# A change to a kernel

A Trainium2 kernel in Tile. Each change is traced through the code before it is run; then its result is given, and at the end why.

## The inputs

The reference program's inputs, by name, type and shape:

~~~text
L0_attn_x: float32 [1, 2048, 512]
L0_attn_w_qkv: float32 [1536, 512]
L0_attn_b_qkv: float32 [1536]
L0_attn_w_out: float32 [512, 512]
L0_attn_b_out: float32 [512]
L0_ffn_gate_W_packed: int32 [4096, 256]
L0_ffn_gate_scales: float32 [4096, 16]
L0_ffn_up_W_packed: int32 [4096, 256]
L0_ffn_up_scales: float32 [4096, 16]
L0_ffn_down_W_packed: int32 [512, 2048]
L0_ffn_down_scales: float32 [512, 128]
~~~

## The kernel

This version passes the check below. Parts that the changes do not touch are left out, as marked.

~~~python
import math
from contextlib import ExitStack
import concourse.bass as bass
import concourse.tile as tile
from concourse import mybir
from concourse.masks import make_identity
from concourse._compat import with_exitstack
F32 = mybir.dt.float32
F16 = mybir.dt.float16
BF16 = mybir.dt.bfloat16
U32 = mybir.dt.uint32
I32 = mybir.dt.int32
AF = mybir.ActivationFunctionType
ALU = mybir.AluOpType
AX = mybir.AxisListType
P = 128
S = 2048
D = 512
H = 16
HD = 32
NT = S // P
NB = S // 512
NG = 8
NPAIR = H // 2
NQ = H // 4
EPS = 1e-5
STARTS = (0, 4, 12, 24)
MASKED = -1e30
@with_exitstack
def macaron_kernel(ctx: ExitStack, tc: tile.TileContext, x, packed, scales, wqk, bqk, wv, bv, wo, bo, out):
    nc = tc.nc
    PSUM = bass.MemoryType.PSUM
    const = ctx.enter_context(tc.tile_pool(name="const", bufs=1))
    res = ctx.enter_context(tc.tile_pool(name="res", bufs=1))
    small = ctx.enter_context(tc.tile_pool(name="small", bufs=2))
    store = ctx.enter_context(tc.tile_pool(name="store", bufs=1, space=bass.MemoryType.DRAM))
    ps_one = ctx.enter_context(tc.tile_pool(name="ps_one", bufs=7, space=PSUM))
    ps_acc = ctx.enter_context(tc.tile_pool(name="ps_acc", bufs=1, space=PSUM))
    xpair = [res.tile([P, 2, D], F32, tag=f"x{t}", name=f"x{t}") for t in range(NT // 2)]
    xs = [xpair[t // 2][:, t % 2, :] for t in range(NT)]
    def load_x(tb):
        for t in range(4 * tb, 4 * tb + 4):
            nc.sync.dma_start(out=xs[t], in_=x[t * P : (t + 1) * P, :])
    load_x(0)
    ident = const.tile([P, P], F32, tag="ident", name="ident")
    make_identity(nc, ident)
    eps = const.tile([P, 1], F32, tag="eps", name="eps")
    nc.gpsimd.memset(eps, EPS)
    ones_b = const.tile([P, P], BF16, tag="ones_b", name="ones_b")
    nc.gpsimd.memset(ones_b, 1.0)
    identb = const.tile([P, P], BF16, tag="identb", name="identb")
    make_identity(nc, identb)
    mask_f = const.tile([P, P], F32, tag="mask_f", name="mask_f")
    nc.gpsimd.memset(mask_f, 0.0)
    nc.gpsimd.affine_select(
        out=mask_f, in_=mask_f, compare_op=ALU.is_ge, fill=MASKED, base=0, pattern=[[-1, P]], channel_multiplier=1
    )
    mask_b = const.tile([P, P], BF16, tag="mask_b", name="mask_b")
    nc.gpsimd.tensor_copy(mask_b, mask_f)
    def norm_steps(phase, tb, t_out, temp, on_act=False):
        nm = f"{phase}_{tb}"
        mv = small.tile([P, 4, 2], F32, tag="mv", name=f"mv_{nm}")
        rstd = small.tile([P, 4], F32, tag="rstd", name=f"rstd_{nm}")
        nbias = small.tile([P, 4], F32, tag="nbias", name=f"nbias_{nm}")
        def moments(i):
            st = small.tile([P, 6], F32, tag="st", name=f"st_{nm}_{i}")
            nc.vector.bn_stats(out=st, in_=xs[4 * tb + i])
            nc.vector.bn_aggr(out=mv[:, i, :], in_=st)
        def stats(i):
            moments(i)
            moments(i + 1)
            if i == 2:
                nc.scalar.activation(rstd, mv[:, :, 1], AF.Sqrt, bias=eps)
                nc.vector.reciprocal(rstd, rstd)
                if on_act:
                    nc.vector.scalar_tensor_tensor(nbias, mv[:, :, 0], -1.0, rstd, ALU.mult, ALU.mult)
        xn = [None] * 4
        def normalize(i):
            xn[i] = temp(f"xn_{nm}_{i}")
            if on_act:
                nc.scalar.activation(xn[i], xs[4 * tb + i], AF.Identity, bias=nbias[:, i : i + 1], scale=rstd[:, i : i + 1])
            else:
                nc.vector.tensor_scalar(
                    xn[i], xs[4 * tb + i], mv[:, i, 0:1], rstd[:, i : i + 1], ALU.subtract, ALU.mult
                )
        def transpose(i):
            xnv = xn[i].rearrange("t (jc p b) -> t jc b p", jc=2, b=2)
            pt = ps_one.tile([P, 4, P], F32, tag="one", name=f"pt_{nm}_{i}")
            for k in range(4):
                nc.tensor.transpose(pt[:, k, :], xnv[:, k // 2, k % 2, :], ident)
            nc.scalar.copy(t_out[:, :, i * P : (i + 1) * P], pt)
        steps = [lambda i=i: stats(i) for i in (0, 2)]
        for i in range(5):
            if i < 4:
                steps.append(lambda i=i: normalize(i))
            if i > 0:
                steps.append(lambda i=i: transpose(i - 1))
        return steps
    def x_transposed(phase, tb):
        return res.tile([P, 4, 512], F32, tag=f"xT{tb}", name=f"xT_{phase}_{tb}")
    kept = {}
    def ffn(phase, finish, behind, ready=()):
        with tc.tile_pool(name=f"w{phase}", bufs=1) as wp, tc.tile_pool(name=f"dq{phase}", bufs=1) as dq, tc.tile_pool(
            name=f"act{phase}", bufs=1
        ) as ap:
            def load_codes(m, g, h):
                nm = f"{phase}_{m}_{g}_{h}"
                pk = dq.tile([P, 512], I32, tag="pk", name=f"pk_{nm}", bufs=2)
                sc = dq.tile([P, 512], F32, tag="sc", name=f"sc_{nm}", bufs=2)
                if m < 2:
                    cols = slice(256 * h, 256 * h + 256)
                    nc.sync.dma_start(out=pk.rearrange("p (c n) -> p c n", c=2), in_=packed[m][g][:, :, cols])
                    for c in range(2):
                        nc.sync.dma_start(
                            out=sc[:, bass.ts(c, 256)],
                            in_=scales[m][g, c][:, cols].unsqueeze(1).to_broadcast([8, 16, 256]),
                        )
                else:
                    nc.sync.dma_start(out=pk, in_=packed[m][g][:, h, :])
                    nc.sync.dma_start(out=sc, in_=scales[m][g, h].unsqueeze(1).to_broadcast([8, 16, 512]))
                return pk, sc
            def dequant_steps(m, g, h, pk, sc, dest):
                nm = f"{phase}_{m}_{g}_{h}"
                w = pk.bitcast(U32)
                mag = dq.tile([P, 512], U32, tag="mag", name=f"mag_{nm}")
                val = dq.tile([P, 512, 2], F16, tag="val", name=f"val_{nm}")
                f16 = mag.bitcast(F16)
                v16 = val.rearrange("p n b -> p (n b)")
                v32 = v16.bitcast(U32)
                tsc, stt = nc.vector.tensor_scalar, nc.vector.scalar_tensor_tensor
                def scaled(b):
                    o, v, s = dest(b), val[:, :, b], sc
                    if m < 2:
                        v, s = [t.rearrange("p (i n) -> p i n", i=4) for t in (v, s)]
                    else:
                        v, s = [t.rearrange("p (h n) -> p h n", h=2) for t in (v, s)]
                    stt(o, v, 0.25, s, ALU.mult, ALU.mult)
                return [
                    lambda: tsc(mag, w, 9, 0x0E00, ALU.logical_shift_left, ALU.bitwise_and),
                    lambda: stt(mag, w, 21, mag, ALU.logical_shift_left, ALU.bitwise_or),
# ... lines 141 to 143 left out
                    lambda: tsc(v16, f16, 2.0, -4.0, ALU.mult, ALU.add),
                    lambda: nc.vector.tensor_tensor(v16, f16, v16, ALU.min),
                    lambda: stt(v32, w, 0x80008000, v32, ALU.bitwise_and, ALU.bitwise_or),
                    lambda: scaled(0),
                    lambda: scaled(1),
                ]
            def keep(key, w):
                kept[key] = store.tile(list(w.shape), F32, tag=f"kept_{key}", name=f"kept_{key}")
                nc.sync.dma_start(out=kept[key], in_=w)
            class Rows:
                def __init__(self, g, h):
                    self.w = wp.tile([P, 2, 7, 2, P], F32, tag="w", name=f"w_{phase}_{g}_{h}", bufs=2)
                    self.g, self.h = g, h
                    self.codes = [None, None]
                    if phase == 2:
                        nc.sync.dma_start(out=self.w, in_=kept[g, h])
                def load(self, m):
                    self.codes[m] = load_codes(m, self.g, self.h)
                def steps(self, m):
                    w = self.w[:, m]
                    a11, a21, a12, a22, s3, s2, s4 = [w[:, i] for i in range(7)]
                    eng = nc.gpsimd
                    return dequant_steps(
                        m, self.g, self.h, *self.codes[m],
                        lambda b: w[:, :4, b, :],
                    ) + [
                        lambda: eng.tensor_tensor(s3, a11, a21, ALU.subtract),
                        lambda: eng.tensor_tensor(a21, a21, a22, ALU.add),
                        lambda: eng.tensor_tensor(s2, a21, a11, ALU.subtract),
                        lambda: eng.tensor_tensor(s4, a12, s2, ALU.subtract),
                    ]
                def keep(self):
                    keep((self.g, self.h), self.w)
                def factors(self, m):
                    a11, s1, a12, a22, s3, s2, s4 = [self.w[:, m, i] for i in range(7)]
                    return [None, a11, a12, s4, a22, s1, s2, s3]
            xT, xsum = {}, {}
            def token_sums(tp, eng):
                b1, b2 = xT[2 * tp], xT[2 * tp + 1]
                t = xsum[tp] = wp.tile([P, 3, 2, 512], F32, tag=f"xsum{tp}", name=f"xsum_{phase}_{tp}")
                b11, b21, b12, b22 = b1[:, 0:2, :], b1[:, 2:4, :], b2[:, 0:2, :], b2[:, 2:4, :]
                t3, t2, t4 = [t[:, i] for i in range(3)]
                return [
                    lambda: eng.tensor_tensor(t3, b22, b12, ALU.subtract),
                    lambda: eng.tensor_tensor(b12, b12, b11, ALU.subtract),
                    lambda: eng.tensor_tensor(t2, b22, b12, ALU.subtract),
                    lambda: eng.tensor_tensor(t4, b21, t2, ALU.subtract),
                ]
            def token_factors(tp):
                b1, b2, t = xT[2 * tp], xT[2 * tp + 1], xsum[tp]
                b11, b21, t1, b22 = b1[:, 0:2, :], b1[:, 2:4, :], b2[:, 0:2, :], b2[:, 2:4, :]
                t3, t2, t4 = [t[:, i] for i in range(3)]
                return [None, b11, b21, b22, t4, t1, t2, t3]
            background = []
            def pump(n):
                for _ in range(min(n, len(background))):
                    background.pop(0)()
            def product(ps, a, b):
                for j in range(2):
                    nc.tensor.matmul(ps, lhsT=a[:, j, :], rhs=b[:, j, :], start=(j == 0), stop=(j == 1))
            stt, tt = nc.vector.scalar_tensor_tensor, nc.vector.tensor_tensor
            ORDER = (1, 2, 6, 7, 5, 4, 3)
            def slot(g, rows, tp, sums, fill, rate):
                b = token_factors(tp)
                inter = [
                    ap.tile(
                        [P, 2, 512], F32, tag=f"i{rows.h}_{tb}" if rows.h == 0 else f"i1_{tb % 2}",
                        name=f"inter_{phase}_{g}_{rows.h}_{tb}",
                    )
                    for tb in (2 * tp, 2 * tp + 1)
                ]
                gate = {}
                def gelu(cell, c):
                    nc.scalar.activation(c, c, AF.Gelu_apprx_tanh)
                    gate[cell] = c
                def gated(cell, c):
                    tt(inter[cell % 10 - 1][:, cell // 10 - 1, :], gate[cell], c, ALU.mult)
                for m, done in ((0, gelu), (1, gated)):
                    a = rows.factors(m)
                    nm = f"{phase}_{g}_{rows.h}_{tp}"
                    names = ("pg", "pu")
                    def temp(k, bufs=2):
                        return ap.tile([P, 512], F32, tag=k, name=f"{k}_{m}_{nm}", bufs=bufs)
                    for i in ORDER:
                        ps = ps_one.tile([P, 512], F32, tag="one", name=f"{names[m]}{i}_{nm}")
                        product(ps, a[i], b[i])
                        if i == 1:
                            u2 = temp("u2", 1)
                            nc.scalar.copy(u2, ps)
                        elif i == 2:
                            c11 = temp("c11")
                            tt(c11, ps, u2, ALU.add)
                            done(11, c11)
                        elif i == 6:
                            tt(u2, ps, u2, ALU.add)
                        elif i == 7:
                            u3 = temp("u3")
                            tt(u3, ps, u2, ALU.add)
                        elif i == 5:
                            u4 = temp("u4")
                            nc.scalar.copy(u4, ps)
                            c22 = temp("c22")
                            tt(c22, ps, u3, ALU.add)
                            nc.gpsimd.tensor_tensor(u4, u4, u2, ALU.add)
                            done(22, c22)
                        elif i == 4:
                            tt(u3, ps, u3, ALU.add)
                            done(21, u3)
                        else:
                            tt(u4, ps, u4, ALU.add)
                            done(12, u4)
                        pump(rate)
                        if sums:
                            sums.pop(0)()
                        if fill:
                            fill.pop(0)()
                return inter
            def down_pieces(g, tp, wd, inter):
                (i0a, i0b), (i1a, i1b) = inter
                s = ap.tile([P, 3, 2, 512], F32, tag="s", name=f"s_{phase}_{g}_{tp}")
                s3, s2, s4 = [s[:, i] for i in range(3)]
                eng, parts = (nc.gpsimd, 2) if phase == 1 else (nc.vector, 1)
                sums = []
                for q in range(parts):
                    cols = bass.ts(q, 512 // parts)
                    a11, a21, a12, a22, d3, d2, d4 = [t[:, :, cols] for t in (i0a, i0b, i1a, i1b, s3, s2, s4)]
                    sums += [
                        lambda o=d3, x=a11, y=a21: eng.tensor_tensor(o, x, y, ALU.subtract),
                        lambda o=a21, x=a21, y=a22: eng.tensor_tensor(o, x, y, ALU.add),
                        lambda o=d2, x=a21, y=a11: eng.tensor_tensor(o, x, y, ALU.subtract),
                        lambda o=d4, x=a12, y=d2: eng.tensor_tensor(o, x, y, ALU.subtract),
                    ]
                a = [None, i0a, i1a, s4, i1b, i0b, s2, s3]
                b11, t1, b21, b22, t3, t2, t4 = [wd[:, i] for i in range(7)]
                b = [None, b11, b21, b22, t4, t1, t2, t3]
                u = {}
                def piece(i, q):
                    nm = f"{phase}_{g}_{tp}_{q}"
                    ps = ps_one.tile([P, 2, 256], F32, tag="one", name=f"po{i}_{nm}")
                    for j in range(2):
                        for k in range(2):
                            nc.tensor.matmul(
                                ps[:, j, :], lhsT=a[i][:, k, bass.ts(2 * q + j, P)], rhs=b[i][:, k, :],
                                start=(k == 0), stop=(k == 1),
                            )
                    x1, x2 = xpair[4 * tp + q], xpair[4 * tp + 2 + q]
                    x11, x12, x21, x22 = [x_[:, :, h : h + 256] for x_ in (x1, x2) for h in (0, 256)]
                    def from_bank(dst, other):
                        stt(dst, ps, 0.5, other, ALU.mult, ALU.add)
                    def add(dst, other):
                        nc.gpsimd.tensor_tensor(dst, dst, other, ALU.add)
                    def copied(key, bufs):
                        u[key, q] = ap.tile([P, 2, 256], F32, tag=f"d{key}", name=f"d{key}_{nm}", bufs=bufs)
                        nc.scalar.mul(u[key, q], ps, 0.5)
                    if i == 1:
                        copied(2, 2)
                    elif i == 2:
                        from_bank(x11, x11)
                        add(x11, u[2, q])
                    elif i == 4:
                        from_bank(x21, x21)
                    elif i == 6:
                        from_bank(u[2, q], u[2, q])
                    elif i == 5:
                        copied(4, 1)
                        from_bank(x22, x22)
                        add(u[4, q], u[2, q])
                    elif i == 7:
                        from_bank(u[2, q], u[2, q])
                        add(x21, u[2, q])
                        add(x22, u[2, q])
                    else:
                        from_bank(u[4, q], u[4, q])
                        add(x12, u[4, q])
                        if g == NG - 1:
                            for t0 in (8 * tp + 2 * q, 8 * tp + 4 + 2 * q):
                                for t in (t0, t0 + 1):
                                    finish(t)
                order = [(i, q) for q in range(2) for i in (1, 2, 4)] + [(i, q) for q in range(2) for i in (6, 5, 7, 3)]
                return sums, [lambda i=i, q=q: piece(i, q) for i, q in order]
            def down_steps(wd, g):
                steps = []
                for c in range(2):
                    steps += dequant_steps(2, g, c, *load_codes(2, g, c), lambda b, c=c: wd[:, 2 * c : 2 * c + 2, b, :])
                b11, b12, b21, b22, t3, t2, t4 = [wd[:, i] for i in range(7)]
                eng = nc.gpsimd
                return steps + [
                    lambda: eng.tensor_tensor(t3, b22, b12, ALU.subtract),
                    lambda: eng.tensor_tensor(b12, b12, b11, ALU.subtract),
                    lambda: eng.tensor_tensor(t2, b22, b12, ALU.subtract),
                    lambda: eng.tensor_tensor(t4, b21, t2, ALU.subtract),
                ]
            def run(steps):
                for f in steps:
                    f()
            def normed(nm):
                return ap.tile([P, D], F32, tag="u3", name=nm, bufs=2)
            rows = Rows(0, 0)
            if phase == 1:
                rows.load(0)
                load_x(1)
                rows.load(1)
                load_x(2)
                load_x(3)
            for tb in range(NB):
                xT[tb] = ready[tb] if tb < len(ready) else x_transposed(f"f{phase}", tb)
            norms = [norm_steps(f"f{phase}", tb, xT[tb], normed) if tb >= len(ready) else [] for tb in range(NB)]
            run(norms[0])
            if phase == 1:
                run(rows.steps(0))
            run(norms[1] + token_sums(0, nc.vector))
            if phase == 1:
                run(rows.steps(1))
            background += norms[2] + norms[3] + token_sums(1, nc.gpsimd)
            fill = ([], [])
            for g in range(NG):
                second = Rows(g, 1)
                if phase == 1:
                    for m in range(2):
                        second.load(m)
                    for m in range(2):
                        background += second.steps(m)
                    rows.keep()
                first = [slot(g, rows, 0, *fill, 2 if g > 0 else 4)]
                pump(1 << 30)
                wd = wp.tile([P, 7, 2, 256], F32, tag="wd", name=f"wd_{phase}_{g}")
                if phase == 1:
                    background += down_steps(wd, g)
                    second.keep()
                else:
                    nc.sync.dma_start(out=wd, in_=kept[g])
                first.append(slot(g, rows, 1, [], [], 1))
                last = [slot(g, second, 0, [], [], 1)]
                pump(1 << 30)
                fill = down_pieces(g, 0, wd, [first[0], last[0]])
                if g + 1 < NG:
                    rows = Rows(g + 1, 0)
                    if phase == 1:
                        for m in range(2):
                            rows.load(m)
                            background += rows.steps(m)
                if phase == 1:
                    keep(g, wd)
                last.append(slot(g, second, 1, *fill, 2))
                pump(1 << 30)
                fill = down_pieces(g, 1, wd, [first[1], last[1]])
            run(fill[0])
            steps = behind(normed)
            for i, piece in enumerate(fill[1]):
                piece()
                if i > 1:
                    run(steps[:2])
                    del steps[:2]
            run(steps)
    def attention(xT, xT_f):
        with tc.tile_pool(name="aw", bufs=1) as aw, tc.tile_pool(name="qk", bufs=1) as qkp, tc.tile_pool(
            name="pp", bufs=3
        ) as pp, tc.tile_pool(name="an", bufs=2) as an:
            wqk_sb = aw.tile([P, 2, 4, P], F32, tag="wqk", name="wqk_0")
            nc.sync.dma_start(out=wqk_sb, in_=wqk[0])
            wv_sb = aw.tile([P, 4, D], F32, tag="wv", name="wv_sb")
            bv_sb = aw.tile([P, D], F32, tag="bv", name="bv_sb")
            bqk_sb = aw.tile([P, 2, NQ], F32, tag="bqk", name="bqk_sb")
            bo_sb = aw.tile([P, D], F32, tag="bo", name="bo_sb")
            wo_sb = aw.tile([P, 4, D], F32, tag="wo", name="wo_sb")
            nc.sync.dma_start(out=bqk_sb, in_=bqk)
            nc.sync.dma_start(out=wv_sb, in_=wv)
            nc.sync.dma_start(out=bv_sb, in_=bv.partition_broadcast(P))
            nc.sync.dma_start(out=wo_sb, in_=wo)
            nc.sync.dma_start(out=bo_sb, in_=bo.partition_broadcast(P))
            qT = [qkp.tile([P, S], F32, tag=f"qT{i}", name=f"qT{i}") for i in range(2)]
            kT = [qkp.tile([P, S], F32, tag=f"kT{i}", name=f"kT{i}") for i in range(2)]
            mrow = qkp.tile([P, S], BF16, tag="mrow", name="mrow")
            split = [qkp.tile([P, 4, 64], BF16, tag=f"split{i}", name=f"split{i}") for i in range(2)]
            for t in split:
                nc.gpsimd.memset(t, 0.0)
            dens = [qkp.tile([P, 512], F32, tag=f"den{i}", name=f"den{i}") for i in range(2)]
            for t in dens:
                nc.gpsimd.memset(t, 1.0)
            vaug = qkp.tile([P, NT, NPAIR // 2, 3 * HD], F32, tag="vaug", name="vaug")
            for t in range(NT):
                nc.gpsimd.memset(vaug[:, t, :, HD : 2 * HD], 1.0)
            def normed(nm):
                return an.tile([P, D], F32, tag="both", name=nm)
            norms = []
            for tb in (2, 3):
                xT.append(x_transposed("a", tb))
                norms += norm_steps("a", tb, xT[tb], normed, True)
            def project_qk(u):
                w = wqk_sb
                if u > 0:
                    w = aw.tile([P, 2, 4, P], F32, tag="wqk", name=f"wqk_{u}")
                    nc.sync.dma_start(out=w, in_=wqk[u])
                def piece(tb, j):
                    ps = ps_one.tile([P, 512], F32, tag="one", name=f"pqk_{u}_{j}_{tb}")
                    for k in range(4):
                        nc.tensor.matmul(ps, lhsT=w[:, j, k, :], rhs=xT[tb][:, k, :], start=(k == 0), stop=(k == 3))
                    bias = bqk_sb[:, j, u : u + 1]
                    if j == 0 or u == 0:
                        nc.scalar.activation((qT, kT)[j][u % 2][:, bass.ts(tb, 512)], ps, AF.Identity, bias=bias)
                    else:
                        nc.vector.tensor_scalar(kT[u % 2][:, bass.ts(tb, 512)], ps, bias, None, ALU.add)
                return [lambda tb=tb, j=j: piece(tb, j) for tb in range(NB) for j in range(2)]
            def project_v(half):
                def piece(t2):
                    ps = ps_one.tile([P, 2, 256], F32, tag="one", name=f"pv_{half}_{t2}")
                    for i in range(2):
                        t = 2 * t2 + i
                        for k in range(4):
                            nc.tensor.matmul(
                                ps[:, i, :],
                                lhsT=xT[t // 4][:, k, (t % 4) * P : (t % 4 + 1) * P],
                                rhs=wv_sb[:, k, bass.ts(half, 256)],
                                start=(k == 0),
                                stop=(k == 3),
                            )
                    for i in range(2):
                        nc.vector.tensor_tensor(
                            vaug[:, 2 * t2 + i, :, :].rearrange("p h (b d) -> p h b d", d=HD)[:, :, ::2, :],
                            ps[:, i, :].rearrange("p (h b d) -> p h b d", b=2, d=HD),
                            bv_sb[:, bass.ts(half, 256)].rearrange("p (h b d) -> p h b d", b=2, d=HD),
                            ALU.add,
                        )
                return [lambda t2=t2: piece(t2) for t2 in range(NT // 2)]
            def project_out(u):
                def piece(t):
                    po = ps_one.tile([P, 512], F32, tag="one", name=f"pp_{u}_{t}")
                    nc.tensor.matmul(
                        po, lhsT=attnT[u][:, bass.ts(t, P)], rhs=wo_sb[:, u, :], start=True, stop=True
                    )
                    nc.vector.tensor_tensor(xs[t], po, xs[t], ALU.add)
                return [lambda t=t: piece(t) for t in range(NT)]
            def quadrant(p, a):
                r = 2 * (p % 2) + a
                return slice(HD * r, HD * r + HD)
            later, divisions = [], []
            pending, avs = [], [None]
            def run_later(now):
                while later and later[0][0] <= now:
                    later.pop(0)[1]()
            def maxima(p):
                q, k = qT[(p // 2) % 2], kT[(p // 2) % 2]
                for g in range(NB):
                    parts = an.tile([P, 2, 4, g + 1], F32, tag=f"parts{g}", name=f"parts_{p}_{g}")
                    steps = [(i, kb) for i in range(4) for kb in range(g)] + [(i, g) for i in (3, 2, 1, 0)]
                    for i, kb in steps:
# ... lines 490 to 492 left out
                        def matmuls(a):
                            r = quadrant(p, a)
                            ps[a] = ps_one.tile([P, 512], F32, tag="one", name=f"pm_{p}_{g}_{i}_{kb}_{a}")
                            nc.tensor.matmul(
                                ps[a][:, :n], lhsT=q[r, bass.ts(4 * g + i, P)], rhs=k[r, kb * 512 : kb * 512 + n],
                                start=True, stop=not on_pe,
                            )
                        def mask():
                            if on_pe:
                                for a in range(2):
                                    nc.tensor.matmul(ps[a][:, n - P : n], lhsT=identb, rhs=mask_b, start=False, stop=True)
                        def rest(now):
                            for a in range(2):
                                if kb == g and not on_pe:
                                    own = ps[a][:, n - P : n]
                                    nc.vector.tensor_tensor(own, own, mask_f, ALU.add)
                                nc.vector.tensor_reduce(parts[:, a, i, kb : kb + 1], ps[a][:, :n], AX.X, ALU.max)
                            if i == 0 and kb == g:
                                finish(now)
                        def finish(now):
                            nmax = an.tile([P, 2, 4], F32, tag="nmax", name=f"nmax_{p}_{g}")
# ... lines 514 to 516 left out
                            for j in range(3):
                                piece = sp.rearrange("p i (a c) -> p a i c", c=HD)[:, :, :, j]
                                nc.gpsimd.tensor_copy(piece, left)
                                if j < 2:
                                    nxt = an.tile([P, 2, 4], F32, tag=f"left{j}", name=f"left{j}_{p}_{g}")
                                    nc.gpsimd.tensor_tensor(nxt, left, piece, ALU.subtract)
                                    left = nxt
                            def rows(g=g, sp=sp):
                                h = slice(64 * (p % 2), 64 * (p % 2) + 64)
                                row = ps_one.tile([P, 512], BF16, tag="one", name=f"row_{p}_{g}")
                                for b in range(4):
                                    nc.tensor.transpose(row[h, bass.ts(b, P)], sp[:, b, :], identb)
                                nc.scalar.copy(mrow[h, bass.ts(g, 512)], row[h, :])
# ... lines 530 to 532 left out
            def attend(p):
                q, k, m = qT[(p // 2) % 2], kT[(p // 2) % 2], mrow
                if p % 2 == 0:
                    attnT[p // 2] = an.tile([P, S], F32, tag="attnT", name=f"attnT_{p // 2}", bufs=3)
                dst = attnT[p // 2]
                def values(g, c, off, pt):
                    if c == 0:
                        avs[0] = ps_acc.tile([P, 512], F32, tag="acc", name=f"av_{p}_{g}")
# ... lines 541 to 549 left out
                    if c == 4 * g + 3:
                        both = an.tile([P, 512], F32, tag="both", name=f"both_{p}_{g}")
# ... lines 552 to 556 left out
                        def chunk(j):
                            nc.vector.reciprocal(rc[:, bass.ts(j, P)], rc[:, bass.ts(j, P)])
                            for a in range(2):
                                v = slice(3 * HD * a, 3 * HD * a + HD)
                                nc.gpsimd.tensor_tensor(
                                    dst[quadrant(p, a), bass.ts(4 * g + j, P)],
                                    both[v, bass.ts(j, P)], rc[v, bass.ts(j, P)], ALU.mult,
                                )
                        divisions.extend([None] * 2 + [lambda j=j: chunk(j) for j in range(4)])
                for g in range(NB):
                    for c in range(4 * g + 4):
                        off = max(0, c - 4 * g) * P
                        ps = [None, None]
                        def maxrows(a):
                            r = quadrant(p, a)
                            ps[a] = ps_one.tile([P, 512], F32, tag="one", name=f"ps_{p}_{g}_{c}_{a}")
                            nc.tensor.matmul(
                                ps[a][:, off:],
                                lhsT=ones_b[r.start : r.start + 3, :],
                                rhs=m[r.start : r.start + 3, g * 512 + off : (g + 1) * 512],
                                start=True, stop=False,
                            )
                        def matmuls(a):
                            r = quadrant(p, a)
                            nc.tensor.matmul(
                                ps[a][:, off:],
                                lhsT=k[r, bass.ts(c, P)],
                                rhs=q[r, g * 512 + off : (g + 1) * 512],
                                start=False, stop=True,
                            )
                        def rest():
                            pt = pp.tile([P, 2, 512], F32, tag="pt", name=f"pt_{p}_{g}_{c}")
# ... lines 589 to 609 left out
            def spread(*lists):
                out = [[] for _ in range(NB)]
                for pieces in lists:
                    n = len(pieces) // NB
                    for g in range(NB):
                        out[g] += pieces[n * g : n * g + n]
                return out
            def block_of(n):
                return max(g for g in range(NB) if STARTS[g] <= n)
            def after_step(diagonal, fill, masks):
                nonlocal now
                now += 1
                run_later(now)
                if divisions and not (divisions[0] and diagonal and masks):
                    step = divisions.pop(0)
                    if step:
                        step()
                if diagonal:
                    for _ in range(-(-len(fill[0]) // fill[1])):
                        fill[0].pop(0)()
                    fill[1] -= 1
            qk, v = project_qk(0), project_v(0)
            for piece in qk[:4]:
                piece()
                for step in norms[:3]:
                    step()
                del norms[:3]
            fill = qk[4:6] + v[:2] + qk[6:8] + v[2:]
            for n, (matmuls, mask, rest, diagonal) in enumerate(maxima(0)):
                for a in range(2):
                    matmuls(a)
# ... lines 641 to 643 left out
                run_later(now)
                for step in norms[:2]:
                    step()
                del norms[:2]
                if n >= 4 and (n - STARTS[block_of(n)]) % (block_of(n) + 1) == 0:
                    fill.pop(0)()
            assert not fill
            plan = {
                0: lambda: spread(project_qk(1)),
                2: lambda: spread(project_qk(2)),
                3: lambda: spread(project_out(0)),
                4: lambda: spread(project_v(1)[2:] + [lambda: None] * 2, project_qk(3)),
                5: lambda: spread(project_out(1)),
            }
            for p in range(NPAIR):
                fills = plan[p]() if p in plan else [[] for _ in range(NB)]
                if p == 4:
                    for piece in project_v(1)[:2]:
                        piece()
                extra = {}
                if p + 1 == NPAIR:
                    o2, o3 = project_out(2), project_out(3)
                    fills = [o2[:4], o2[4:8], o2[8:12] + o3[:4], o2[12:] + o3[8:12]]
                    for i in range(4):
                        extra.setdefault(STARTS[3] + 1 + 2 * i, []).append(o3[4 + i])
                    for tb in range(2):
                        xT_f.append(x_transposed("f2", tb))
                        steps = norm_steps(
                            "f2", tb, xT_f[tb], lambda nm: an.tile([P, D], F32, tag="xn", name=nm)
                        )
                        for i, step in enumerate(steps):
                            extra.setdefault(STARTS[3] + (2 + i if tb == 0 else 9 + i // 2), []).append(step)
                ahead = maxima(p + 1) if p + 1 < NPAIR else iter(())
                for n, (maxrows, matmuls, rest, diagonal) in enumerate(attend(p)):
                    if n in STARTS:
                        fill = [fills[STARTS.index(n)], 4]
                    if p == 0 and n < NT:
                        nc.gpsimd.tensor_tensor(xs[n], xs[n], bo_sb, ALU.add)
                    other = next(ahead, None)
                    for a in range(2):
                        maxrows(a)
# ... lines 685 to 691 left out
                    rest()
                    after_step(diagonal, fill, other is not None)
                    for step in extra.get(n, ()):
                        step()
            assert not later
            while pending:
                pending.pop(0)()
            for step in divisions:
                if step:
                    step()
            for piece in o3[12:]:
                piece()
    xT_a = []
    def norms_behind(temp):
        steps = []
        for tb in range(2):
            xT_a.append(x_transposed("a", tb))
            steps += norm_steps("a", tb, xT_a[tb], temp)
        return steps
    ffn(1, lambda t: None, norms_behind)
    xT_f = []
    attention(xT_a, xT_f)
    ffn(2, lambda t: nc.sync.dma_start(out=out[t * P : (t + 1) * P, :], in_=xs[t]), lambda temp: [], xT_f)
def kernel(
    L0_attn_x,
    L0_attn_w_qkv,
    L0_attn_b_qkv,
    L0_attn_w_out,
    L0_attn_b_out,
    L0_ffn_gate_W_packed,
    L0_ffn_gate_scales,
    L0_ffn_up_W_packed,
    L0_ffn_up_scales,
    L0_ffn_down_W_packed,
    L0_ffn_down_scales,
):
    import numpy as np
    import concourse.bacc as bacc
    from concourse.bass_utils import run_bass_kernel_spmd
    def rows(w):
        return np.asarray(w).reshape(NG, 2, P, 2, -1)
    def codes(w):
        return rows(w).reshape(NG, 2, P, 2, 2, P).transpose(0, 5, 4, 1, 3, 2).reshape(NG, P, 2, 512)
    def blocks(s):
        return rows(s).reshape(NG, 2, P, 2, 2, 8).transpose(0, 4, 5, 1, 3, 2).reshape(NG, 2, 8, 512)
    wqkv, bqkv = np.asarray(L0_attn_w_qkv), np.asarray(L0_attn_b_qkv)
    layout = {
        "x": np.asarray(L0_attn_x).reshape(S, D),
        "gate_codes": codes(L0_ffn_gate_W_packed),
        "gate_scales": blocks(L0_ffn_gate_scales),
        "up_codes": codes(L0_ffn_up_W_packed),
        "up_scales": blocks(L0_ffn_up_scales),
        "down_codes": np.asarray(L0_ffn_down_W_packed).T.reshape(NG, 2, P, D).transpose(0, 2, 1, 3),
        "down_scales": np.asarray(L0_ffn_down_scales).T.reshape(NG, 2, 8, D),
        "wqk": wqkv[: 2 * D].reshape(2, NQ, P, 2, P, 2).transpose(1, 4, 0, 3, 5, 2).reshape(NQ, P, 2, 4, P),
        "bqk": bqkv[: 2 * D].reshape(2, NQ, P).transpose(2, 0, 1),
        "wv": wqkv[2 * D :].reshape(D, 2, P, 2).transpose(2, 1, 3, 0).reshape(P, 4, D),
        "bv": bqkv[2 * D :],
        "wo": np.asarray(L0_attn_w_out).T.reshape(4, P, D).transpose(1, 0, 2),
        "bo": np.asarray(L0_attn_b_out),
    }
    nc = bacc.Bacc("TRN2", target_bir_lowering=False, num_devices=1)
    arrays, t = {}, {}
    for name, a in layout.items():
        a = np.ascontiguousarray(a)
        arrays[f"in_{name}"] = a
        t[name] = nc.dram_tensor(f"in_{name}", a.shape, mybir.dt.from_np(a.dtype), kind="ExternalInput").ap()
    out = nc.dram_tensor("out_0", (S, D), F32, kind="ExternalOutput").ap()
    names = ("gate", "up", "down")
    with tile.TileContext(nc) as tc:
        with tc.manual_schedule():
            macaron_kernel(
                tc, t["x"], [t[f"{n}_codes"] for n in names], [t[f"{n}_scales"] for n in names],
                t["wqk"], t["bqk"], t["wv"], t["bv"], t["wo"], t["bo"], out,
            )
    r = run_bass_kernel_spmd(nc, [arrays], core_ids=[0])
    return r.results[0]["out_0"].reshape(1, S, D)
~~~

## The check

Each version is built for the chip and then run in the instruction-level simulator with its race detector on. The run must end, and the outputs must be finite and agree with the reference within bounds. A version can fail by a data race, a semaphore race, a deadlock, NaN or inf, wrong values, a read of memory that it has not written, or a refusal by the build. The simulator fills memory that was never written with NaN and refuses most reads of bytes that still belong to an earlier tile. Tile gives a tile its slot at its first write; tiles of one tag take their slots in the order in which the code first writes them, while other ready work may be reordered; a deadlock over slots is found when the kernel is built.

## Change 1, to the kernel above

~~~diff
--- before.py
+++ after.py
@@ -36,6 +36,9 @@
     store = ctx.enter_context(tc.tile_pool(name="store", bufs=1, space=bass.MemoryType.DRAM))
     ps_one = ctx.enter_context(tc.tile_pool(name="ps_one", bufs=7, space=PSUM))
     ps_acc = ctx.enter_context(tc.tile_pool(name="ps_acc", bufs=1, space=PSUM))
+    wts = ctx.enter_context(tc.tile_pool(name="wts", bufs=2))
+    def weights(nm):
+        return wts.tile([P, 7 * 512], F32, tag="w", name=nm)
     xpair = [res.tile([P, 2, D], F32, tag=f"x{t}", name=f"x{t}") for t in range(NT // 2)]
     xs = [xpair[t // 2][:, t % 2, :] for t in range(NT)]
     def load_x(tb):
@@ -96,10 +99,18 @@
             if i > 0:
                 steps.append(lambda i=i: transpose(i - 1))
         return steps
+    def paced(first, second):
+        a, b = [s[:2] + [s[2], s[3], s[5], s[7]] + [s[4], s[6], s[8], s[9]] for s in (first, second)]
+        (a0, a1, *a), (b0, b1, *b) = a, b
+        an, at, bn, bt = a[:4], a[4:], b[:4], b[4:]
+        return [
+            [a0], [a1], [b0, an[0]], [b1, an[1], at[0]], [an[2], at[1]], [an[3], at[2]],
+            [bn[0], at[3]], [bn[1], bt[0]], [bn[2], bt[1]], [bn[3], bt[2]], [bt[3]],
+        ]
     def x_transposed(phase, tb):
         return res.tile([P, 4, 512], F32, tag=f"xT{tb}", name=f"xT_{phase}_{tb}")
     kept = {}
-    def ffn(phase, finish, behind, ready=()):
+    def ffn(phase, finish, behind, loads, ready=(), first_w=None):
         with tc.tile_pool(name=f"w{phase}", bufs=1) as wp, tc.tile_pool(name=f"dq{phase}", bufs=1) as dq, tc.tile_pool(
             name=f"act{phase}", bufs=1
         ) as ap:
@@ -151,12 +162,13 @@
                 kept[key] = store.tile(list(w.shape), F32, tag=f"kept_{key}", name=f"kept_{key}")
                 nc.sync.dma_start(out=kept[key], in_=w)
             class Rows:
-                def __init__(self, g, h):
-                    self.w = wp.tile([P, 2, 7, 2, P], F32, tag="w", name=f"w_{phase}_{g}_{h}", bufs=2)
+                def __init__(self, g, h, w=None):
+                    self.flat = weights(f"w_{phase}_{g}_{h}") if w is None else w
+                    self.w = self.flat.rearrange("p (m i c n) -> p m i c n", m=2, i=7, c=2)
                     self.g, self.h = g, h
                     self.codes = [None, None]
-                    if phase == 2:
-                        nc.sync.dma_start(out=self.w, in_=kept[g, h])
+                    if phase == 2 and w is None:
+                        nc.sync.dma_start(out=self.flat, in_=kept[g, h])
                 def load(self, m):
                     self.codes[m] = load_codes(m, self.g, self.h)
                 def steps(self, m):
@@ -173,7 +185,7 @@
                         lambda: eng.tensor_tensor(s4, a12, s2, ALU.subtract),
                     ]
                 def keep(self):
-                    keep((self.g, self.h), self.w)
+                    keep((self.g, self.h), self.flat)
                 def factors(self, m):
                     a11, s1, a12, a22, s3, s2, s4 = [self.w[:, m, i] for i in range(7)]
                     return [None, a11, a12, s4, a22, s1, s2, s3]
@@ -203,7 +215,8 @@
                     nc.tensor.matmul(ps, lhsT=a[:, j, :], rhs=b[:, j, :], start=(j == 0), stop=(j == 1))
             stt, tt = nc.vector.scalar_tensor_tensor, nc.vector.tensor_tensor
             ORDER = (1, 2, 6, 7, 5, 4, 3)
-            def slot(g, rows, tp, sums, fill, rate):
+            def slot(g, rows, tp, sums, fill, rate, groups=()):
+                groups = list(groups)
                 b = token_factors(tp)
                 inter = [
                     ap.tile(
@@ -253,6 +266,8 @@
                             tt(u4, ps, u4, ALU.add)
                             done(12, u4)
                         pump(rate)
+                        if groups:
+                            run(groups.pop(0))
                         if sums:
                             sums.pop(0)()
                         if fill:
@@ -338,42 +353,61 @@
                     f()
             def normed(nm):
                 return ap.tile([P, D], F32, tag="u3", name=nm, bufs=2)
-            rows = Rows(0, 0)
+            for tb in range(NB):
+                xT[tb] = ready[tb] if tb < len(ready) else x_transposed(f"f{phase}", tb)
+            norms = [
+                norm_steps(f"f{phase}", tb, xT[tb], normed, True) if tb >= len(ready) else [] for tb in range(NB)
+            ]
+            rows = Rows(0, 0, first_w)
+            second = Rows(0, 1)
             if phase == 1:
                 rows.load(0)
                 load_x(1)
                 rows.load(1)
                 load_x(2)
                 load_x(3)
-            for tb in range(NB):
-                xT[tb] = ready[tb] if tb < len(ready) else x_transposed(f"f{phase}", tb)
-            norms = [norm_steps(f"f{phase}", tb, xT[tb], normed) if tb >= len(ready) else [] for tb in range(NB)]
-            run(norms[0])
-            if phase == 1:
-                run(rows.steps(0))
-            run(norms[1] + token_sums(0, nc.vector))
-            if phase == 1:
-                run(rows.steps(1))
-            background += norms[2] + norms[3] + token_sums(1, nc.gpsimd)
+                run(norms[0][:2])
+                gate, up = rows.steps(0), rows.steps(1)
+                run(gate[:4])
+                run(norms[0][2:])
+                run(gate[4:])
+                run(norms[1][:2])
+                run(up[:4])
+                run(norms[1][2:])
+                run(up[4:10])
+                run(token_sums(0, nc.vector))
+                run(up[10:])
+                for m in range(2):
+                    second.load(m)
+                    background += second.steps(m)
+                rows.keep()
+            else:
+                run(token_sums(0, nc.vector))
+            last_norms = paced(norms[2], norms[3]) + [[s] for s in token_sums(1, nc.gpsimd)]
             fill = ([], [])
             for g in range(NG):
-                second = Rows(g, 1)
-                if phase == 1:
-                    for m in range(2):
-                        second.load(m)
-                    for m in range(2):
-                        background += second.steps(m)
-                    rows.keep()
-                first = [slot(g, rows, 0, *fill, 2 if g > 0 else 4)]
-                pump(1 << 30)
+                if g == 0:
+                    first = [slot(g, rows, 0, *fill, 2)]
+                    pump(1 << 30)
+                    last = [slot(g, second, 0, [], [], 0, last_norms)]
+                else:
+                    second = Rows(g, 1)
+                    if phase == 1:
+                        for m in range(2):
+                            second.load(m)
+                            background += second.steps(m)
+                        rows.keep()
+                    first = [slot(g, rows, 0, *fill, 2)]
+                    pump(1 << 30)
                 wd = wp.tile([P, 7, 2, 256], F32, tag="wd", name=f"wd_{phase}_{g}")
                 if phase == 1:
                     background += down_steps(wd, g)
                     second.keep()
                 else:
                     nc.sync.dma_start(out=wd, in_=kept[g])
-                first.append(slot(g, rows, 1, [], [], 1))
-                last = [slot(g, second, 0, [], [], 1)]
+                first.append(slot(g, rows, 1, [], [], 1 if g > 0 else 2))
+                if g > 0:
+                    last = [slot(g, second, 0, [], [], 1)]
                 pump(1 << 30)
                 fill = down_pieces(g, 0, wd, [first[0], last[0]])
                 if g + 1 < NG:
@@ -384,36 +418,34 @@
                             background += rows.steps(m)
                 if phase == 1:
                     keep(g, wd)
+                if g + 1 == NG:
+                    loads()
                 last.append(slot(g, second, 1, *fill, 2))
                 pump(1 << 30)
                 fill = down_pieces(g, 1, wd, [first[1], last[1]])
             run(fill[0])
-            steps = behind(normed)
-            for i, piece in enumerate(fill[1]):
+            groups = behind(normed)
+            for piece in fill[1]:
                 piece()
-                if i > 1:
-                    run(steps[:2])
-                    del steps[:2]
-            run(steps)
-    def attention(xT, xT_f):
+                if groups:
+                    run(groups.pop(0))
+            for group in groups:
+                run(group)
+    def attention(xT, xT_f, wqk_wv, next_w):
         with tc.tile_pool(name="aw", bufs=1) as aw, tc.tile_pool(name="qk", bufs=1) as qkp, tc.tile_pool(
             name="pp", bufs=3
         ) as pp, tc.tile_pool(name="an", bufs=2) as an:
-            wqk_sb = aw.tile([P, 2, 4, P], F32, tag="wqk", name="wqk_0")
-            nc.sync.dma_start(out=wqk_sb, in_=wqk[0])
-            wv_sb = aw.tile([P, 4, D], F32, tag="wv", name="wv_sb")
-            bv_sb = aw.tile([P, D], F32, tag="bv", name="bv_sb")
+            wqk_sb, wv_sb, bv_sb = qkv_views(wqk_wv)
+            wo_bo = weights("wo_bo")
+            wo_sb = wo_bo[:, : 4 * D].rearrange("p (u n) -> p u n", u=4)
+            bo_sb = wo_bo[:, 4 * D : 5 * D]
+            mrow = wo_bo[:, 5 * D :].bitcast(BF16)
             bqk_sb = aw.tile([P, 2, NQ], F32, tag="bqk", name="bqk_sb")
-            bo_sb = aw.tile([P, D], F32, tag="bo", name="bo_sb")
-            wo_sb = aw.tile([P, 4, D], F32, tag="wo", name="wo_sb")
             nc.sync.dma_start(out=bqk_sb, in_=bqk)
-            nc.sync.dma_start(out=wv_sb, in_=wv)
-            nc.sync.dma_start(out=bv_sb, in_=bv.partition_broadcast(P))
             nc.sync.dma_start(out=wo_sb, in_=wo)
             nc.sync.dma_start(out=bo_sb, in_=bo.partition_broadcast(P))
             qT = [qkp.tile([P, S], F32, tag=f"qT{i}", name=f"qT{i}") for i in range(2)]
             kT = [qkp.tile([P, S], F32, tag=f"kT{i}", name=f"kT{i}") for i in range(2)]
-            mrow = qkp.tile([P, S], BF16, tag="mrow", name="mrow")
             split = [qkp.tile([P, 4, 64], BF16, tag=f"split{i}", name=f"split{i}") for i in range(2)]
             for t in split:
                 nc.gpsimd.memset(t, 0.0)
@@ -431,9 +463,6 @@
                 norms += norm_steps("a", tb, xT[tb], normed, True)
             def project_qk(u):
                 w = wqk_sb
-                if u > 0:
-                    w = aw.tile([P, 2, 4, P], F32, tag="wqk", name=f"wqk_{u}")
-                    nc.sync.dma_start(out=w, in_=wqk[u])
                 def piece(tb, j):
                     ps = ps_one.tile([P, 512], F32, tag="one", name=f"pqk_{u}_{j}_{tb}")
                     for k in range(4):
@@ -655,7 +684,13 @@
                 4: lambda: spread(project_v(1)[2:] + [lambda: None] * 2, project_qk(3)),
                 5: lambda: spread(project_out(1)),
             }
+            refill = {1: 2, 3: 3}
+            nc.sync.dma_start(out=wqk_sb, in_=wqk[1])
             for p in range(NPAIR):
+                if p in refill:
+                    nc.sync.dma_start(out=wqk_sb, in_=wqk[refill[p]])
+                if p == 5:
+                    next_w()
                 fills = plan[p]() if p in plan else [[] for _ in range(NB)]
                 if p == 4:
                     for piece in project_v(1)[:2]:
@@ -701,17 +736,26 @@
                     step()
             for piece in o3[12:]:
                 piece()
-    xT_a = []
+    xT_a, xT_f, early = [], [], {}
     def norms_behind(temp):
-        steps = []
         for tb in range(2):
             xT_a.append(x_transposed("a", tb))
-            steps += norm_steps("a", tb, xT_a[tb], temp)
-        return steps
-    ffn(1, lambda t: None, norms_behind)
-    xT_f = []
-    attention(xT_a, xT_f)
-    ffn(2, lambda t: nc.sync.dma_start(out=out[t * P : (t + 1) * P, :], in_=xs[t]), lambda temp: [], xT_f)
+        return paced(*[norm_steps("a", tb, xT_a[tb], temp, True) for tb in range(2)])
+    def qkv_views(t):
+        wqk_sb = t[:, : 2 * D].rearrange("p (j k n) -> p j k n", j=2, k=4)
+        return wqk_sb, t[:, 2 * D : 6 * D].rearrange("p (k n) -> p k n", k=4), t[:, 6 * D :]
+    def load_qkv():
+        early["qkv"] = t = weights("wqk_wv")
+        wqk_sb, wv_sb, bv_sb = qkv_views(t)
+        nc.sync.dma_start(out=wqk_sb, in_=wqk[0])
+        nc.sync.dma_start(out=wv_sb, in_=wv)
+        nc.sync.dma_start(out=bv_sb, in_=bv.partition_broadcast(P))
+    def load_first():
+        early["ffn"] = weights("w_2_0_0")
+        nc.sync.dma_start(out=early["ffn"], in_=kept[0, 0])
+    ffn(1, lambda t: None, norms_behind, load_qkv)
+    attention(xT_a, xT_f, early["qkv"], load_first)
+    ffn(2, lambda t: nc.sync.dma_start(out=out[t * P : (t + 1) * P, :], in_=xs[t]), lambda temp: [], lambda: None, xT_f, early["ffn"])
 def kernel(
     L0_attn_x,
     L0_attn_w_qkv,
~~~

### Trace

**Step 1. Hunks, in order.**
- New pool `wts`, bufs=2, tag "w", `[P, 3584]` F32, made by `weights(nm)`.
- `paced(first, second)` regroups two ten-step norm lists into groups. `ffn` gains `loads` and `first_w`.
- `Rows` takes a `weights` tile `flat`, viewed as `[P,2,7,2,128]`; `keep` stores `flat`.
- `slot` gains `groups` and runs one group per trip.
- `ffn` start: norms on ScalarE, `second = Rows(0, 1)` made early, `last_norms` built from `paced` plus `token_sums(1)`.
- Loop: at g == 0 the order is rows/tp0, second/tp0 with `last_norms`, then rows/tp1. `loads()` runs at the last g.
- `behind` now returns groups, with the leftover ones run at the end.
- Attention: wqk, wv and bv live in one "w" tile; wo, bo and mrow in the other. wqk is refilled in place; `next_w()` runs at p == 5.

**Step 2. Do the shapes and space fit?** `wqk_wv`: 1024 + 2048 + 512 = 3584 floats. `wo_bo`: 2048 + 512 + 1024 = 3584, and 1024 floats bitcast to 2048 BF16, which is S. Each tile is 14336 bytes, two are 28672. In the ffn phases the old "w" tag took the same 28672. In attention the removed tiles were 4096 + 8192 + 2048 + 2048 + 8192 + 4096 = 28672. No growth. `2*7*2*128` = 3584, so the `Rows` view is exact, and `kept[g, h]` is stored and reloaded in the same flat shape.

**Step 3. Does the "w" rotation lock?** Order of first writes near the turn: w_1_7_0, w_1_7_1, wqk_wv, wo_bo, w_2_0_0, w_2_0_1.
- `loads()` stands after `slot(g, rows, 1, ...)`, so every reader of w_1_7_0 is already issued.
- wo_bo takes the slot of w_1_7_1, last read in `slot(g, second, 1, *fill, 2)`, before attention.
- w_2_0_0 is written at p == 5; the last readers of wqk_wv are `project_qk(3)` and `project_v(1)`, spread over p == 4.
- w_2_0_1 waits for wo_bo, whose last readers are the `o3[12:]` pieces at the end of attention.

No cycle shows.

**Step 4. Is each wqk refill in time and not too early?** wqk[1] is loaded after `assert not fill`, when all eight pieces of `project_qk(0)` are issued, and is used at p == 0. wqk[2] loads at p == 1 and is used at p == 2; wqk[3] loads at p == 3 and is used at p == 4. The same tile's accesses give Tile the orders. Closed by `refill = {1: 2, 3: 3}`.

**Step 5. Is `paced` a complete permutation?** `norm_steps` gives 2 stats, then n0, n1, t0, n2, t1, n3, t2, t3: ten steps. Normalizes are s[2], s[3], s[5], s[7]; transposes s[4], s[6], s[8], s[9]. All twenty steps of two blocks appear once. The returned list has six groups on its first line and five on its second: 11 groups.

**Step 6. Do the u3 slots lock inside the g == 0 slot?** `normed` and `temp("u3")` share two slots. From trip 4, the gate tile of cell 21 holds one until m=1, i=4.
- Trip 4: an[1] needs the slot of an[0], freed by at[0] in the same group. at[0] does not need an[1], and PE may go on.
- Trips 5 to 10 repeat this with one free slot, each normalize waiting on the transpose before it.
- Trip 11: the m=1 u3 needs bn[3]'s slot, freed by bt[3] in that trip's group. bt[3] needs only bn[3] and a PSUM bank; seven earlier in tag "one" is trip 8's product, already read by a copy.

Since each transpose that frees a slot runs on PE and does not need the write that waits for it, there is no cycle.

**Step 7. Does every group of `last_norms` run?** The list is `paced(norms[2], norms[3]) + [[s] for s in token_sums(1, nc.gpsimd)]`. `token_sums` returns four lambdas, so there are 11 + 4 = 15 groups.

In `slot` the only consumer is `if groups: run(groups.pop(0))`, once per trip. The trips are two values of m times seven entries of `ORDER`: 14.
- Trips 1 to 11 (through m=1, i=7): the `paced` groups.
- Trip 12 (m=1, i=5): t3 = b22 - b12.
- Trip 13 (i=4): b12 = b12 - b11.
- Trip 14 (i=3): t2 = b22 - b12.

The fifteenth group, `eng.tensor_tensor(t4, b21, t2, ALU.subtract)`, remains in the local copy made by `groups = list(groups)`. After the loops stands only `return inter`. The caller keeps no use of `last_norms`, and the following `pump` works on `background`, which never receives it. Contrast the tail of `ffn`, where `for group in groups: run(group)` takes leftovers.

**Step 8. Who else writes t4, and who reads it?** `xsum[1]` is `[P, 3, 2, 512]`, tag "xsum1", one tile per phase. Slices 0 and 1 get t3 and t2; slice 2 is t4, and no other line names it as an output. The next slot, `slot(g, rows, 1, [], [], 1 if g > 0 else 2)` at g == 0, calls `token_factors(1)`, which returns `[None, b11, b21, b22, t4, t1, t2, t3]`. At i == 4, `product(ps, a[4], b[4])` streams t4 as the matmul's moving operand. Nothing in phase 1 wrote those bytes through this tile. Reordering cannot help: the instruction is never issued.

**Step 9. Remaining places.** `rows.keep()` at g == 0 comes after `run(up[10:])`, and `second.keep()` after the pump that empties `second.steps`. `second.load` takes pk/sc slots whose readers are issued. `norms_behind` yields 11 groups with leftovers run, so it is complete. The ScalarE normalize takes `[P,1]` bias and scale, which the Trainium skill's ScalarE page allows. Phase 2 drops the same fifteenth group. The left-out lines of `dequant_steps` and `attend` do not touch `xsum`.

**Step 10. Weighing.** One fault is certain on every schedule: 15 groups against 14 trips, leaving the t4 third of `xsum1` unwritten. Its first reader is the i == 4 product of the first group's second token pair in phase 1. NaN would follow in the bank and beyond, but the read of unwritten bytes comes first. The forecast is a failure as an uninitialised read, with NaN as the alternative label.

Verdict before the run: it reads memory that it has not written, or goes out of bounds (chance of passing: 3 in 100).

### Result

The version read memory that it had not written, or went out of bounds.

~~~text
RuntimeError: Attempt to read data for sbuf tensor xsum_1_1_306 (id: 71) accessed memory that's uninitialized
~~~

## Trying a fix

Step 7 found this fault: `xsum_1_1_306` is the tile `xsum_1_1`, and step 8's `t4` is its unwritten slice. The repair must issue the fifteenth group before the i == 4 product of the next `slot` call; draining `groups` before `return inter` does so in both phases and for any group count.

~~~diff
--- before.py
+++ after.py
@@ -273,4 +273,6 @@
                         if fill:
                             fill.pop(0)()
+                for group in groups:
+                    run(group)
                 return inter
             def down_pieces(g, tp, wd, inter):
~~~

After 14 trips one group is left, and it now writes `t4` from `b21` and `t2` on GpSimd, before `slot(g, rows, 1, ...)` reads it. Tile orders the write and the read by their accesses. All other `slot` calls pass no groups, so nothing changes there, and no tile or space is added. The remaining risk is a second fault behind the first: the `u3` rotation, the in-place `wqk` refills, or the shared tile that holds `mrow`. None shows one. Chance of passing: 87 in 100.

The patched version passed the check.

The pass confirms that draining `groups` before `return inter` cures the fault in the simulator; the patched version was not run on a chip. It adds no wait beyond what the data need. It keeps the change whole, except that `t4` is issued after the last trip and not within one. Folding two groups of `last_norms` into one, so that 14 remain, would be another place to mend.

## Why change 1 failed

The deciding rule is a count in the code: a list from which `slot` takes one group per trip may hold no more groups than `slot` has trips, unless something runs the rest. In the kernel before the change the four token sums went into `background`, which `pump` emptied before the next slot.

A chip would be harmed: the subtraction is never issued, so the matmul would take whatever bytes lay there (not run).

The trace in hindsight. Steps 7 and 8 decided it, and they hold. Step 9's sentence that the left-out lines of `dequant_steps` "do not touch `xsum`" is a guess; the message does not depend on it. For `attend` the sentence follows from the code, since `xsum` is a local name of `ffn`. The findings of steps 3 and 6 that no slots lock are borne out by the patched version for the build and simulator only, as it keeps those lines. The phase 2 copy of the fault that step 9 names is mended by the same two lines, since both phases go through `slot`.

To carry over. When steps move from a queue that is drained to a list consumed one group per loop trip, count groups against trips and look for the line that runs the leftovers. If none exists, follow the dropped steps' outputs to their first reader.
